# A change to a kernel

A Trainium2 kernel in Tile for eight cores. Each change is traced through the code before it is run; then its result is given, and at the end why.

## The inputs

From the reference program:

~~~python
kernel_name = 'mk_seq_preln_d1_jaxref_r4_509993'
~~~

The reference program's inputs, by name, type and shape, before any split over the cores:

~~~text
L0_attn_x: bfloat16 [4, 1024, 256]
L0_attn_qkv_w: bfloat16 [768, 256]
L0_attn_qkv_b: bfloat16 [768]
L0_attn_proj_w: bfloat16 [256, 256]
L0_attn_proj_b: bfloat16 [256]
L0_ffn_centroids: bfloat16 [8, 256]
L0_ffn_ln_g: bfloat16 [8, 256]
L0_ffn_ln_b: bfloat16 [8, 256]
L0_ffn_w1: bfloat16 [8, 1024, 256]
L0_ffn_b1: bfloat16 [8, 1024]
L0_ffn_w2: bfloat16 [8, 256, 1024]
L0_ffn_b2: bfloat16 [8, 256]
~~~

## The kernel

This version passes the check below.

~~~python
import contextlib
import numpy as np
import concourse.bass as bass
import concourse.tile as tile
from concourse import mybir
from concourse.kernels.custom_comms.mesh import tile_mesh_allgather_device
from concourse.libnrt import PhysicalAddress, get_dma_mask_from_physical, logical_to_physical_core_id
BF = mybir.dt.bfloat16
F32 = mybir.dt.float32
I16 = mybir.dt.int16
ACTF = mybir.ActivationFunctionType
OP = mybir.AluOpType
AX = mybir.AxisListType
P = 128
D = 256
H = 16
S = 1024
Q = 512
E = 8
F = 1024
C = 64
WCOLS = 4360
GROUPS = [list(range(8))]
EPS = 1e-5
SHARD = ("core_a", "core_b", "hbm")
def input_shard_spec():
    return {
        "L0_attn_x": (("core_a", "core_b"), None, None),
        "L0_ffn_w1": (SHARD, None, None),
        "L0_ffn_w2": (SHARD, None, None),
        "L0_ffn_b1": (SHARD, None),
        "L0_ffn_b2": (SHARD, None),
        "L0_ffn_ln_g": (SHARD, None),
        "L0_ffn_ln_b": (SHARD, None),
    }
def _tables():
    import ml_dtypes
    bf = ml_dtypes.bfloat16
    half = 8
    freqs = 1.0 / 10000.0 ** (np.arange(half, dtype=np.float64) / half)
    pos = np.arange(S, dtype=np.float64)
    ang = pos[:, None] * freqs[None, :]
    row = np.zeros((32, S))
    row[0:8] = np.cos(ang).T
    row[8:16] = np.cos(ang).T
    row[16:24] = np.sin(ang).T
    row[24:32] = np.sin(ang).T
    csk = np.tile(row, (4, 1))
    r = np.arange(P)[:, None]
    c = np.arange(64)[None, :]
    capq = np.stack([
        np.concatenate([np.where(r <= 2 * c + p, 1.0, 0.0), csk[:, p::2]], axis=1) for p in range(2)
    ])
    perm = np.zeros((P, 256))
    for h in range(8):
        for r_ in range(16):
            perm[h * 16 + r_, h * 32 + r_] = 1.0
        for r_ in range(8):
            perm[h * 16 + 8 + r_, h * 32 + 16 + r_] = -1.0
            perm[h * 16 + r_, h * 32 + 24 + r_] = 1.0
    ident = np.eye(P)
    dup = np.zeros((P, P))
    lsel = np.zeros((P, 4))
    for j in range(4):
        lsel[32 * j + 16, j] = 1.0
        for r_ in range(32):
            dup[32 * j + r_ % 16, 32 * j + r_] = 1.0
            dup[32 * j + 16 + r_ % 16, 32 * j + r_] = 1.0
    upper = (np.arange(P)[:, None] < np.arange(P)[None, :]).astype(np.float64)
    row0 = np.zeros((P, P))
    row0[0] = 1.0
    off = np.tile(256.0 * np.arange(E), (P, 2))
    ioe = np.tile(8.0 - np.arange(E), (P, 2))
    consta = np.concatenate([ident, perm, dup], axis=1).astype(bf)
    constb = np.concatenate([upper, np.ones((P, P)), row0, lsel, off, ioe], axis=1).astype(bf)
    slots = np.tile((np.arange(E)[:, None] * 256 + np.arange(C)[None, :]).reshape(1, -1), (P, 1)).astype(np.int16)
    return dict(csk=csk.astype(bf), capq=capq.astype(bf), consta=consta, constb=constb, slots=slots)
def kernel(tc: tile.TileContext, ins: dict, outs: list) -> None:
    nc = tc.nc
    out = outs[0]
    T = {k: nc.inline_tensor(v, name="tab_" + k) for k, v in _tables().items()}
    par = nc.sync.snap(nc.sync.partition_id() % 2, min_val=0, max_val=1)
    parq = nc.tensor.snap(nc.tensor.partition_id() % 2, min_val=0, max_val=1)
    x = ins["L0_attn_x"]
    qkv_w = ins["L0_attn_qkv_w"]
    with contextlib.ExitStack() as es:
        cp = es.enter_context(tc.sbuf_pool(name="const", bufs=1))
        wk = es.enter_context(tc.sbuf_pool(name="work", bufs=2))
        pp = es.enter_context(tc.sbuf_pool(name="pexp", bufs=8))
        psS = es.enter_context(tc.psum_pool(name="psS", bufs=2))
        psO = es.enter_context(tc.psum_pool(name="psO", bufs=1))
        psM = es.enter_context(tc.psum_pool(name="psM", bufs=3))
        def sb(shape, dt, name, pool=cp, **kw):
            kw.setdefault("tag", name)
            return pool.tile(shape, dt, name=name, **kw)
        def M(shape=(P, 512), dt=F32):
            return psM.tile(list(shape), dt, name="M")
        xk = sb([P, 8, D], BF, "xk")
        xv = x[0].rearrange("(t p) d -> p t d", p=P)
        nc.sync.dma_start(out=xk[:, 0:4, :], in_=xv[:, 0:4, :])
        wq = sb([P, 6, D], BF, "wq")
        wqv = qkv_w.rearrange("(t p) d -> p t d", p=P)
        nc.scalar.dma_start(out=wq[:, 0:4, :], in_=wqv[:, 0:4, :])
        ca = sb([P, 512], BF, "ca")
        nc.sync.dma_start(out=ca[:], in_=T["consta"][:, :])
        ident, perm, dup = ca[:, 0:128], ca[:, 128:384], ca[:, 384:512]
        csk = sb([P, S], BF, "csk")
        nc.scalar.dma_start(out=csk[:, 0:512], in_=T["csk"][:, 0:512])
        bq = sb([6, P], BF, "bq")
        nc.sync.dma_start(out=bq[:], in_=ins["L0_attn_qkv_b"].rearrange("(t p) -> t p", p=P))
        w1n = sb([P, 8, D], BF, "w1n")
        nc.scalar.dma_start(out=w1n[:], in_=ins["L0_ffn_w1"][0].rearrange("(t p) d -> p t d", p=P))
        capq = sb([P, 64 + Q], BF, "capq")
        nc.sync.dma_start(out=capq[:], in_=T["capq"][bass.ds(par, 1)].rearrange("o p c -> p (o c)"))
        cap, csq = capq[:, 0:64], capq[:, 64:64 + Q]
        nc.scalar.dma_start(out=wq[:, 4:6, :], in_=wqv[:, 4:6, :])
        w2n = sb([P, 2, F], BF, "w2n")
        nc.sync.dma_start(out=w2n[:], in_=ins["L0_ffn_w2"][0].rearrange("(t p) d -> p t d", p=P))
        gb = sb([2, D], BF, "gb")
        nc.sync.dma_start(out=gb[0:1, :], in_=ins["L0_ffn_ln_g"][:, :])
        nc.sync.dma_start(out=gb[1:2, :], in_=ins["L0_ffn_ln_b"][:, :])
        vb = sb([P, D], BF, "vb")
        nc.scalar.dma_start(out=vb[:], in_=ins["L0_attn_qkv_b"][512:768].partition_broadcast(P))
        b1o = sb([8, P], BF, "b1o")
        nc.sync.dma_start(out=b1o[:], in_=ins["L0_ffn_b1"][0].rearrange("(t p) -> t p", p=P))
        b2o = sb([P, D], BF, "b2o")
        nc.sync.dma_start(out=b2o[:], in_=ins["L0_ffn_b2"][0].partition_broadcast(P))
        nc.sync.dma_start(out=xk[:, 4:8, :], in_=xv[:, 4:8, :])
        cb = sb([P, 420], BF, "cb")
        nc.sync.dma_start(out=cb[:], in_=T["constb"][:, :])
        upper, ones, row0 = cb[:, 0:128], cb[:, 128:256], cb[:, 256:384]
        lsel, off, ioe = cb[:, 384:388], cb[:, 388:404], cb[:, 404:420]
        nc.sync.dma_start(out=csk[:, 512:1024], in_=T["csk"][:, 512:1024])
        pw = sb([P, 2, D], BF, "pw")
        nc.sync.dma_start(out=pw[:], in_=ins["L0_attn_proj_w"].rearrange("(t p) d -> p t d", p=P))
        cen = sb([E, D], BF, "cen")
        nc.sync.dma_start(out=cen[:], in_=ins["L0_ffn_centroids"][:, :])
        xq = sb([P, 4, D], BF, "xq")
        nc.sync.dma_start(
            out=xq[:].unsqueeze(2),
            in_=x[0].rearrange("(t p two) d -> p t two d", t=4, p=P, two=2)[:, :, bass.ds(par, 1), :],
        )
        pb = sb([P, D], BF, "pb")
        nc.sync.dma_start(out=pb[:], in_=ins["L0_attn_proj_b"][:].partition_broadcast(P))
        pbr = sb([2, P], BF, "pbr")
        nc.sync.dma_start(out=pbr[:], in_=ins["L0_attn_proj_b"].rearrange("(t p) -> t p", p=P))
        slots = sb([P, 512], I16, "slots")
        nc.sync.dma_start(out=slots[:], in_=T["slots"][:, :])
        warm = sb([P, 1], F32, "warm")
        nc.vector.memset(warm[:], 0.0)
        mhalf = sb([P, 4], F32, "mhalf")
        nc.vector.memset(mhalf[:], -0.5)
        nc.scalar.activation(out=warm[:], in_=warm[:], func=ACTF.Exp)
        v32 = sb([P, 8, H, 32], BF, "v32")
        xT = sb([P, 2, S], BF, "xT")
        xh = sb([P, 8, D], BF, "xh")
        mv = sb([P, 8, 2], F32, "mv")
        wT = sb([P, 2, 2, 512], BF, "wT")
        bT = sb([P, 6], BF, "bT")
        bias = sb([P, 2, 4], F32, "bias")
        k32 = sb([P, 4, S], BF, "k32")
        q32 = sb([P, 4, Q], BF, "q32")
        wvT = sb([P, 2, D], BF, "wvT")
        mine = sb([P, WCOLS], BF, "mine")
        every = sb([P, 8, WCOLS], BF, "every")
        w1r = sb([P, 2, F], BF, "w1r")
        gbT = sb([P, 2, 2], F32, "gbT")
        lnbT = sb([P, 2], BF, "lnbT")
        b1T = sb([P, 8], F32, "b1T")
        b1p = sb([P, 8], BF, "b1p")
        attnT = sb([P, 4, Q], BF, "attnT")
        pwp = sb([P, 2, H, 32], BF, "pwp")
        projT = sb([P, 4, 272], BF, "projT")
        xqT = sb([P, 2, Q], BF, "xqT")
        cT = sb([P, 2, 16], BF, "cT")
        pbT = sb([P, 2], BF, "pbT")
        mv2 = sb([P, 4, 2], F32, "mv2")
        hat = sb([P, 4, D], BF, "hat")
        base = sb([P, 4, D], F32, "base", tag="xk")
        alpha = sb([P, 4], F32, "alpha")
        oh = sb([P, 4, 8], BF, "oh")
        pos = sb([P, 4], F32, "pos")
        sel = sb([P, 4, 512], BF, "sel", tag="w1n")
        selT = sb([P, 2, 4, 256], BF, "selT", tag="xh")
        xg = sb([P, 2, 2, 512], BF, "xg")
        ysb = sb([P, 2, 4, D], BF, "ysb")
        cep = sb([P, 4, D], BF, "cep")
        fin = sb([P, 2, 512], BF, "fin")
        allf = sb([P, 8, 2, 512], BF, "allf")
        nc.vector.memset(v32[:], 0.0)
        nc.gpsimd.memset(v32[:, :, :, 16:17], 1.0)
        nc.gpsimd.memset(pwp[:], 0.0)
        def ln_stats(hf):
            for t in range(4 * hf, 4 * hf + 4):
                st = wk.tile([P, 6], F32, name="st")
                nc.vector.bn_stats(out=st[:], in_=xk[:, t, :])
                nc.vector.bn_aggr(out=mv[:, t, :], in_=st[:])
            r = sb([P, 4], F32, "l1_%d" % hf)
            nc.vector.tensor_scalar(out=r[:], in0=mv[:, 4 * hf:4 * hf + 4, 1], scalar1=EPS, scalar2=None, op0=OP.add)
            nc.gpsimd.tensor_tensor(out=r[:], in0=r[:], in1=mhalf[:], op=OP.pow)
            for tt in range(4):
                t = 4 * hf + tt
                nc.vector.tensor_scalar(out=xh[:, t, :], in0=xk[:, t, :], scalar1=mv[:, t, 0:1],
                                        scalar2=r[:, tt:tt + 1], op0=OP.subtract, op1=OP.mult)
        def ln_T(hf, d):
            ps = M((P, 512), BF)
            for tt in range(4):
                nc.tensor.transpose(out=ps[:, tt * P:(tt + 1) * P], in_=xh[:, 4 * hf + tt, d * P:(d + 1) * P],
                                    identity=ident)
            if d == 1 and hf == 0:
                nc.scalar.copy(out=xT[:, d, hf * 512:(hf + 1) * 512], in_=ps[:])
            else:
                nc.vector.tensor_copy(out=xT[:, d, hf * 512:(hf + 1) * 512], in_=ps[:])
        def qkw(qk):
            ps2 = psS.tile([P, 2, 512], F32, name="S")
            for d in range(2):
                for rt in range(2):
                    nc.tensor.matmul(out=ps2[:, d, rt * 256:(rt + 1) * 256],
                                     lhsT=wq[:, 2 * qk + rt, d * P:(d + 1) * P], rhs=perm, start=True, stop=True)
            nc.scalar.copy(out=wT[:, :, qk, :], in_=ps2[:])
        def qkbias():
            ps = M((P, 6), BF)
            nc.tensor.transpose(out=ps[:], in_=bq[:], identity=ident[0:6, 0:6])
            nc.vector.tensor_copy(out=bT[:], in_=ps[:])
            ps = M((P, 8))
            for qk in range(2):
                for g in range(4):
                    nc.tensor.matmul(out=ps[:, qk * 4 + g:qk * 4 + g + 1], lhsT=perm[:, (g % 2) * P:(g % 2 + 1) * P],
                                     rhs=bT[:, 2 * qk + g // 2:2 * qk + g // 2 + 1], start=True, stop=True)
            nc.vector.tensor_copy(out=bias[:].rearrange("p a b -> p (a b)"), in_=ps[:])
        qtmp = {}
        def do_k(hf, g):
            ps = M()
            for d in range(2):
                nc.tensor.matmul(out=ps[:], lhsT=wT[:, d, 1, g * P:(g + 1) * P],
                                 rhs=xT[:, d, hf * 512:(hf + 1) * 512], start=(d == 0), stop=(d == 1))
            nc.vector.scalar_tensor_tensor(out=k32[:, g, hf * 512:(hf + 1) * 512], in0=ps[:],
                                           scalar=bias[:, 1, g:g + 1], in1=csk[:, hf * 512:(hf + 1) * 512],
                                           op0=OP.add, op1=OP.mult)
        def do_q(hf, g):
            ps = M((P, 2, 256))
            for d in range(2):
                nc.tensor.matmul(out=ps[:, 0, :], lhsT=wT[:, d, 0, g * P:(g + 1) * P],
                                 rhs=xT[:, d, hf * 512:(hf + 1) * 512][:, bass.ds(parq, 256, 2)],
                                 start=(d == 0), stop=(d == 1))
            qt = wk.tile([P, 256], BF, name="qt")
            nc.vector.scalar_tensor_tensor(out=qt[:], in0=ps[:, 0, :], scalar=bias[:, 0, g:g + 1],
                                           in1=csq[:, hf * 256:(hf + 1) * 256], op0=OP.add, op1=OP.mult)
            qtmp[hf, g] = (ps, qt)
        def do_qdup(hf, g):
            ps, qt = qtmp.pop((hf, g))
            nc.tensor.matmul(out=ps[:, 1, :], lhsT=dup, rhs=qt[:], start=True, stop=True)
            nc.vector.tensor_copy(out=q32[:, g, hf * 256:(hf + 1) * 256], in_=ps[:, 1, :])
        def wv():
            ps = M((P, 2, D), BF)
            for d in range(2):
                for rt in range(2):
                    nc.tensor.transpose(out=ps[:, d, rt * P:(rt + 1) * P], in_=wq[:, 4 + rt, d * P:(d + 1) * P],
                                        identity=ident)
            nc.scalar.copy(out=wvT[:], in_=ps[:])
        def do_v(k2):
            ps = M((P, 2, D))
            for i in range(2):
                kt = 2 * k2 + i
                for d in range(2):
                    nc.tensor.matmul(out=ps[:, i, :], lhsT=xT[:, d, kt * P:(kt + 1) * P], rhs=wvT[:, d, :],
                                     start=(d == 0), stop=(d == 1))
            nc.vector.tensor_tensor(out=v32[:, 2 * k2:2 * k2 + 2, :, 0:16],
                                    in0=ps[:].rearrange("p i (h r) -> p i h r", r=16),
                                    in1=vb[:].rearrange("p (h r) -> p h r", r=16).unsqueeze(1).to_broadcast(
                                        [P, 2, H, 16]), op=OP.add)
        def w_small():
            ps = M((P, 12), BF)
            for d in range(2):
                nc.tensor.transpose(out=ps[:, 2 * d:2 * d + 2], in_=gb[:, d * P:(d + 1) * P], identity=ident[0:2, 0:2])
            nc.tensor.transpose(out=ps[:, 4:12], in_=b1o[:], identity=ident[0:8, 0:8])
            nc.vector.tensor_copy(out=gbT[:].rearrange("p a b -> p (a b)"), in_=ps[:, 0:4])
            nc.vector.tensor_copy(out=lnbT[:], in_=ps[:, 0:4].rearrange("p (a b) -> p a b", b=2)[:, :, 1])
            nc.vector.tensor_copy(out=b1T[:], in_=ps[:, 4:12])
        def do_w(i):
            ps = M((P, 8, P), BF)
            pf = ps[:].rearrange("p a b -> p (a b)")
            if i < 2:
                for ft in range(8):
                    nc.tensor.transpose(out=ps[:, ft, :], in_=w1n[:, ft, i * P:(i + 1) * P], identity=ident)
                nc.scalar.copy(out=w1r[:, i, :], in_=pf)
                nc.vector.tensor_scalar(out=mine[:, i * 1024:(i + 1) * 1024], in0=pf, scalar1=gbT[:, i, 0:1],
                                        scalar2=None, op0=OP.mult)
            else:
                for k in range(8):
                    ft, dt = (i - 2) * 4 + k // 2, k % 2
                    nc.tensor.transpose(out=ps[:, k, :], in_=w2n[:, dt, ft * P:(ft + 1) * P], identity=ident)
                if i == 2:
                    nc.scalar.copy(out=mine[:, i * 1024:(i + 1) * 1024], in_=pf)
                else:
                    nc.vector.tensor_copy(out=mine[:, i * 1024:(i + 1) * 1024], in_=pf)
        def w_bias():
            ps = M((P, 8))
            for i in range(16):
                ft, d = i // 2, i % 2
                nc.tensor.matmul(out=ps[:, ft:ft + 1], lhsT=w1r[:, d, ft * P:(ft + 1) * P], rhs=lnbT[:, d:d + 1],
                                 start=(d == 0), stop=(d == 1))
            nc.vector.tensor_tensor(out=b1p[:], in0=ps[:], in1=b1T[:], op=OP.add)
            nc.vector.tensor_scalar(out=mine[:, 4096:4104], in0=b1p[:], scalar1=-1.0, scalar2=None, op0=OP.mult)
            ps = M((P, D))
            for ft in range(8):
                nc.tensor.matmul(out=ps[:], lhsT=b1p[:, ft:ft + 1].to_broadcast([P, P]),
                                 rhs=mine[:, 2048 + ft * 256:2048 + (ft + 1) * 256], start=(ft == 0), stop=(ft == 7))
            nc.vector.tensor_tensor(out=mine[:, 4104:4360], in0=ps[:], in1=b2o[:], op=OP.add)
        ptiles = {}
        def widths(hf, m):
            res = []
            o = 0
            for kt in (2 * m, 2 * m + 1):
                c0 = max(0, 64 * kt - 256 * hf)
                res.append((kt, c0, 256 - c0, o))
                o += 256 - c0
            return res, o
        stiles = {}
        def do_s(u):
            hf, g, m, pr = u
            res, W = widths(hf, m)
            ps = psS.tile([P, 2, 512], F32, name="S")
            for kt, c0, w, o in res:
                for jj in range(2):
                    j = 2 * pr + jj
                    nc.tensor.matmul(out=ps[:, jj, o:o + w],
                                     lhsT=k32[32 * j:32 * j + 32, g, kt * P:(kt + 1) * P],
                                     rhs=q32[32 * j:32 * j + 32, g, hf * 256 + c0:hf * 256 + 256],
                                     start=True, stop=True)
            stiles[u] = ps
        def do_e(u):
            hf, g, m, pr = u
            res, W = widths(hf, m)
            ps = stiles.pop(u)
            pt = pp.tile([P, 2, 512], BF, name="pt")
            nc.scalar.activation(out=pt[:, :, 0:W], in_=ps[:, :, 0:W], func=ACTF.Exp, scale=0.25)
            if 2 * m >= 4 * hf:
                w0 = res[0][2]
                v = pt[:, :, 0:2 * w0].rearrange("p j (b c) -> p j b c", b=2)[:, :, :, 0:64]
                nc.gpsimd.tensor_tensor(out=v, in0=v,
                                        in1=cap.unsqueeze(1).unsqueeze(1).to_broadcast([P, 2, 2, 64]), op=OP.mult)
            ptiles[u] = pt
        otiles = {}
        def do_pv(hf, g, m):
            res, W = widths(hf, m)
            if m == 0:
                otiles[hf, g] = psO.tile([P, 256], F32, name="O")
            o_ = otiles[hf, g]
            pts = [ptiles.pop((hf, g, m, pr)) for pr in range(2)]
            for kt, c0, w, o in res:
                for j in range(4):
                    nc.tensor.matmul(out=o_[32 * j:32 * j + 32, c0:256], lhsT=v32[:, kt, 4 * g + j, :],
                                     rhs=pts[j // 2][:, j % 2, o:o + w], start=(kt == 0), stop=(kt == 4 * hf + 3),
                                     skip_group_check=True)
        ntmp = {}
        def norm_a(hf, g):
            o_ = otiles.pop((hf, g))
            oa = wk.tile([P, 256], BF, name="oa")
            nc.vector.tensor_copy(out=oa[:], in_=o_[:])
            ntmp[hf, g] = oa
        def norm_b(hf, g):
            oa = ntmp[hf, g]
            ps = M((P, 2, 4))
            for qt in range(2):
                nc.tensor.matmul(out=ps[:, qt, :], lhsT=oa[:, qt * P:(qt + 1) * P], rhs=lsel, start=True, stop=True)
            rl = wk.tile([P, 2, 4], BF, name="rl")
            with nc.allow_low_precision("reciprocal of the softmax sum feeds a bf16 product"):
                nc.vector.reciprocal(out=rl[:], in_=ps[:])
            rx = wk.tile([P, 2, 4, 32], BF, name="rx")
            nc.vector.tensor_copy(out=rx[:], in_=rl[:].unsqueeze(3).to_broadcast([P, 2, 4, 32]))
            ntmp[hf, g] = (oa, rx)
        def norm_c(hf, g):
            oa, rx = ntmp.pop((hf, g))
            lb = M((P, 256))
            for qt in range(2):
                nc.tensor.matmul(out=lb[:, qt * P:(qt + 1) * P],
                                 lhsT=rx[:, qt].rearrange("p a b -> p (a b)"), rhs=ident, start=True, stop=True)
            nc.vector.tensor_tensor(out=attnT[:, g, hf * 256:(hf + 1) * 256], in0=oa[:], in1=lb[:], op=OP.mult)
        chl = sb([E, 2, D], BF, "chl")
        def prep_0():
            nc.gpsimd.tensor_copy(out=pwp[:, :, :, 0:16], in_=pw[:].rearrange("p t (h r) -> p t h r", r=16))
            sm = sb([E, 1], F32, "sm")
            nc.vector.tensor_reduce(out=sm[:], in_=cen[:], axis=AX.X, op=OP.add)
            nc.vector.tensor_scalar(out=sm[:], in0=sm[:], scalar1=1.0 / D, scalar2=None, op0=OP.mult)
            cc_ = sb([E, D], F32, "cc_")
            nc.vector.tensor_scalar(out=cc_[:], in0=cen[:], scalar1=sm[:], scalar2=None, op0=OP.subtract)
            nc.vector.tensor_copy(out=chl[:, 0, :], in_=cc_[:])
            nc.vector.tensor_tensor(out=chl[:, 1, :], in0=cc_[:], in1=chl[:, 0, :], op=OP.subtract)
        def prep_T(dt):
            ps = M((P, 4, P), BF)
            for g in range(4):
                nc.tensor.transpose(out=ps[:, g, :],
                                    in_=pwp[:, dt, 4 * g:4 * g + 4, :].rearrange("p a b -> p (a b)"), identity=ident)
            nc.vector.tensor_copy(out=projT[:, :, dt * P:(dt + 1) * P], in_=ps[:])
        def prep_c():
            ps = M((P, 36), BF)
            for d in range(2):
                for i in range(2):
                    nc.tensor.transpose(out=ps[:, d * 16 + i * 8:d * 16 + i * 8 + 8],
                                        in_=chl[:, i, d * P:(d + 1) * P], identity=ident[0:8, 0:8])
            nc.tensor.transpose(out=ps[:, 32:34], in_=pbr[:], identity=ident[0:2, 0:2])
            nc.vector.tensor_copy(out=cT[:].rearrange("p a b -> p (a b)"), in_=ps[:, 0:32])
            nc.vector.tensor_copy(out=pbT[:], in_=ps[:, 32:34])
        def prep_cw():
            ps = M((P, 4, 8))
            for g in range(4):
                for i in range(4):
                    dt, hl = i // 2, i % 2
                    nc.tensor.matmul(out=ps[:, g, :],
                                     lhsT=pwp[:, dt, 4 * g:4 * g + 4, :].rearrange("p a b -> p (a b)"),
                                     rhs=cT[:, dt, hl * 8:hl * 8 + 8], start=(i == 0), stop=(i == 3))
            nc.vector.tensor_copy(out=projT[:, :, 256:264], in_=ps[:])
            nc.vector.tensor_tensor(out=projT[:, :, 264:272], in0=ps[:], in1=projT[:, :, 256:264], op=OP.subtract)
        def prep_x(d):
            ps = M((P, 4, P), BF)
            for t in range(4):
                nc.tensor.transpose(out=ps[:, t, :], in_=xq[:, t, d * P:(d + 1) * P], identity=ident)
            nc.vector.tensor_copy(out=xqT[:, d, :], in_=ps[:].rearrange("p a b -> p (a b)"))
        x2ps = {}
        def proj_pre(t):
            ps = M((P, 272))
            x2ps[t] = ps
            nc.tensor.matmul(out=ps[:, 0:256], lhsT=ident, rhs=xq[:, t, :], start=True, stop=False,
                             skip_group_check=True)
            nc.tensor.matmul(out=ps[:, 0:256], lhsT=row0, rhs=pb[:], start=False, stop=False, skip_group_check=True)
            for d in range(2):
                nc.tensor.matmul(out=ps[:, 256:272], lhsT=xqT[:, d, t * P:(t + 1) * P], rhs=cT[:, d, :],
                                 start=False, stop=False, skip_group_check=True)
                nc.tensor.matmul(out=ps[:, 256:272], lhsT=pbT[:, d:d + 1].to_broadcast([P, P]), rhs=cT[:, d, :],
                                 start=False, stop=False, skip_group_check=True)
        def proj_g(t, g):
            nc.tensor.matmul(out=x2ps[t][:], lhsT=attnT[:, g, t * P:(t + 1) * P], rhs=projT[:, g, :], start=False,
                             stop=(g == 3), skip_group_check=True)
        def proj_n(t, g):
            if ("norm", 0, g) not in done:
                assert any(q[3] == ("norm", 0, g) for q in fq), g
                need(("norm", 0, g))
            proj_g(t, g)
        gt = {}
        iv = ioe.rearrange("p (t e) -> p t e", e=8)
        def gate_a(hf):
            ts = [2 * hf, 2 * hf + 1]
            aff = wk.tile([P, 2, 8], F32, name="aff")
            for i, t in enumerate(ts):
                nc.vector.tensor_reduce(out=aff[:, i, :], in_=x2ps[t][:, 256:272].rearrange("p (a e) -> p e a", a=2),
                                        axis=AX.X, op=OP.add)
            mx = wk.tile([P, 2], F32, name="mx")
            nc.vector.tensor_reduce(out=mx[:], in_=aff[:], axis=AX.X, op=OP.max)
            sc = wk.tile([P, 2, 8], F32, name="sc")
            nc.vector.tensor_tensor(out=sc[:], in0=aff[:], in1=mx[:].unsqueeze(2).to_broadcast([P, 2, 8]), op=OP.is_ge)
            nc.vector.tensor_tensor(out=sc[:], in0=sc[:], in1=iv, op=OP.mult)
            fi = wk.tile([P, 2], F32, name="fi")
            nc.vector.tensor_reduce(out=fi[:], in_=sc[:], axis=AX.X, op=OP.max)
            o2 = oh[:, 2 * hf:2 * hf + 2, :]
            nc.vector.tensor_tensor(out=o2, in0=iv, in1=fi[:].unsqueeze(2).to_broadcast([P, 2, 8]), op=OP.is_equal)
            for t in ts:
                st = wk.tile([P, 6], F32, name="st")
                nc.vector.bn_stats(out=st[:], in_=x2ps[t][:, 0:256])
                nc.vector.bn_aggr(out=mv2[:, t, :], in_=st[:])
            gt[hf] = mx
        def gate_b(hf):
            ts = [2 * hf, 2 * hf + 1]
            mx = gt.pop(hf)
            o2 = oh[:, 2 * hf:2 * hf + 2, :]
            rk = M((P, 2, 8))
            nc.tensor.matmul(out=rk[:], lhsT=ident, rhs=off.rearrange("p (t e) -> p t e", e=8), start=True, stop=False,
                             skip_group_check=True)
            nc.tensor.matmul(out=rk[:], lhsT=upper, rhs=o2, start=False, stop=False, skip_group_check=True)
            nc.tensor.matmul(out=rk[:, 1, :], lhsT=ones, rhs=oh[:, 2 * hf, :], start=False, stop=True,
                             skip_group_check=True)
            var = mv2[:, 2 * hf:2 * hf + 2, 1]
            rh = wk.tile([P, 2], F32, name="rh")
            nc.vector.tensor_scalar(out=rh[:], in0=var, scalar1=1.0 + EPS, scalar2=EPS * EPS, op0=OP.mult, op1=OP.add)
            nc.gpsimd.tensor_tensor(out=rh[:], in0=rh[:], in1=mhalf[:, 0:2], op=OP.pow)
            p8 = wk.tile([P, 2, 8], F32, name="p8")
            nc.vector.tensor_tensor(out=p8[:], in0=rk[:], in1=o2, op=OP.mult)
            nc.vector.tensor_reduce(out=pos[:, 2 * hf:2 * hf + 2], in_=p8[:], axis=AX.X, op=OP.add)
            for t in ts:
                nc.vector.tensor_scalar(out=sel[:, t, :], in0=slots[:], scalar1=pos[:, t:t + 1], scalar2=None,
                                        op0=OP.is_equal)
            for i, t in enumerate(ts):
                nc.vector.tensor_scalar(out=hat[:, t, :], in0=x2ps[t][:, 0:256], scalar1=mv2[:, t, 0:1],
                                        scalar2=rh[:, i:i + 1], op0=OP.subtract, op1=OP.mult)
            rr = wk.tile([P, 2], F32, name="rr")
            nc.vector.tensor_scalar(out=rr[:], in0=var, scalar1=EPS, scalar2=None, op0=OP.add)
            nc.gpsimd.tensor_tensor(out=rr[:], in0=rr[:], in1=mhalf[:, 0:2], op=OP.pow)
            th = wk.tile([P, 2], F32, name="th")
            nc.gpsimd.tensor_tensor(out=th[:], in0=mx[:], in1=rr[:], op=OP.mult)
            mr = wk.tile([P, 2], F32, name="mr")
            nc.gpsimd.tensor_tensor(out=mr[:], in0=mv2[:, 2 * hf:2 * hf + 2, 0], in1=rr[:], op=OP.mult)
            r1 = wk.tile([P, 2], F32, name="r1")
            nc.gpsimd.tensor_scalar(out=r1[:], in0=rr[:], scalar1=1.0, scalar2=None, op0=OP.add)
            for i, t in enumerate(ts):
                nc.vector.tensor_scalar(out=base[:, t, :], in0=x2ps[t][:, 0:256], scalar1=r1[:, i:i + 1],
                                        scalar2=mr[:, i:i + 1], op0=OP.mult, op1=OP.subtract)
            gt[hf] = th
        def gate_alpha(hf):
            th = gt.pop(hf)
            nc.scalar.activation(out=th[:], in_=th[:], func=ACTF.Tanh, scale=0.5)
            nc.gpsimd.tensor_scalar(out=alpha[:, 2 * hf:2 * hf + 2], in0=th[:], scalar1=0.5, scalar2=0.5, op0=OP.mult,
                                    op1=OP.add)
        def gather(hf, d):
            ps = M()
            for i in range(2):
                t = 2 * hf + i
                nc.tensor.matmul(out=ps[:], lhsT=hat[:, t, d * P:(d + 1) * P], rhs=sel[:, t, :],
                                 start=(i == 0), stop=(i == 1))
            if hf == 1 and d == 1:
                nc.scalar.copy(out=xg[:, hf, d, :], in_=ps[:])
            else:
                nc.vector.tensor_copy(out=xg[:, hf, d, :], in_=ps[:])
        def mkselT(hf):
            ps = psM.tile([P, 4, 256], BF, name="M")
            for pr in range(4):
                for i in range(2):
                    nc.tensor.transpose(out=ps[:, pr, i * P:(i + 1) * P],
                                        in_=sel[:, 2 * hf + i, pr * P:(pr + 1) * P], identity=ident)
            if hf == 1:
                nc.scalar.copy(out=selT[:, hf], in_=ps[:])
            else:
                nc.vector.tensor_copy(out=selT[:, hf], in_=ps[:])
        hts = {}
        def ffn1(hf, e):
            if hf == 1 and e % 2 == 0:
                ps = psS.tile([P, 8, C], F32, name="S")
            else:
                ps = M((P, 8, C))
            for f in range(8):
                for d in range(2):
                    nc.tensor.matmul(out=ps[:, f, :],
                                     lhsT=every[:, e, d * 1024 + f * P:d * 1024 + (f + 1) * P],
                                     rhs=xg[:, hf, d, e * C:(e + 1) * C], start=(d == 0), stop=(d == 1))
            ht = wk.tile([P, 8, C], BF, name="ht", bufs=4)
            nc.vector.tensor_tensor(out=ht[:], in0=ps[:],
                                    in1=every[:, e, 4096:4104].unsqueeze(2).to_broadcast([P, 8, C]), op=OP.max)
            hts[hf, e] = ht
        def ffn2(hf, pr):
            ps = psO.tile([P, D], F32, name="O") if hf == 1 else M((P, D))
            h2 = [hts.pop((hf, 2 * pr + i)) for i in range(2)]
            for f in range(8):
                for i in range(2):
                    nc.tensor.matmul(out=ps[64 * i:64 * i + 64, :], lhsT=h2[i][:, f, :],
                                     rhs=every[:, 2 * pr + i, 2048 + f * 256:2048 + (f + 1) * 256],
                                     start=(f == 0), stop=(f == 7), skip_group_check=True)
            nc.vector.tensor_tensor(out=ysb[:, hf, pr, :], in0=ps[:], in1=cep[:, pr, :], op=OP.add)
        def mkcep():
            ev = every[:, :, 4104:4360].rearrange("p (r two) d -> p two r d", two=2)
            for i in range(2):
                nc.vector.tensor_copy(out=cep[64 * i:64 * i + 64], in_=ev[64 * i:64 * i + 64, i])
        def combine(hf, i):
            t = 2 * hf + i
            ps = M((P, D))
            for pr in range(4):
                nc.tensor.matmul(out=ps[:], lhsT=selT[:, hf, pr, i * P:(i + 1) * P], rhs=ysb[:, hf, pr, :],
                                 start=(pr == 0), stop=(pr == 3))
            nc.vector.scalar_tensor_tensor(out=fin[:, hf, i * D:(i + 1) * D], in0=ps[:], scalar=alpha[:, t:t + 1],
                                           in1=base[:, t, :], op0=OP.mult, op1=OP.add)
        def store(hf):
            ov = out.rearrange("b (t q two) d -> b q two t d", t=4, q=P, two=2)
            for b in range(4):
                for p2 in range(2):
                    c = 2 * b + p2
                    src = fin[:, hf, :] if c == 0 else allf[:, c, hf, :]
                    eng = nc.sync
                    eng.dma_start(out=ov[b][:, p2, 2 * hf:2 * hf + 2, :],
                                  in_=src.rearrange("p (t d) -> p t d", t=2))
        from collections import deque
        fq = deque()
        done = set()
        def add(cost, fn, *a, tag=None):
            fq.append((cost, fn, a, tag))
        def run1():
            c, fn, a, tag = fq.popleft()
            fn(*a)
            done.add(tag)
            return c
        def pump(b):
            while fq and b > 0:
                b -= run1()
        def need(tag):
            while tag not in done and fq:
                run1()
        units = [(0, g, m, pr) for g in range(4) for m in range(2) for pr in range(2)]
        units += [(1, g, m, pr) for g in range(4) for m in range(4) for pr in range(2)]
        ln_stats(0)
        with tc.manual_schedule(engines={mybir.EngineType.PE, mybir.EngineType.Activation}):
            qkw(1)
            qkw(0)
            qkbias()
            ln_T(0, 0)
            ln_T(0, 1)
            do_k(0, 0)
            do_q(0, 0)
            do_qdup(0, 0)
            wv()
            do_s(units[0])
            do_s(units[1])
            ln_stats(1)
            add(.3, do_v, 0)
            add(.3, do_v, 1, tag="vA")
            add(.1, w_small)
            for g in range(1, 4):
                add(.45, do_k, 0, g)
                add(.22, do_q, 0, g)
                add(.11, do_qdup, 0, g, tag=("qk", 0, g))
                if g == 1:
                    for i in range(4):
                        add(.45, do_w, i)
                    add(.3, w_bias)
                    def gath():
                        tile_mesh_allgather_device(tc, every[:], mine[:], "R p f -> S p R f", replica_groups=GROUPS)
                    add(.0, gath)
                if g == 2:
                    add(.22, ln_T, 1, 0)
                    add(.22, ln_T, 1, 1)
            for g in range(4):
                add(.45, do_k, 1, g)
                add(.22, do_q, 1, g)
                add(.11, do_qdup, 1, g, tag=("qk", 1, g))
                if g == 0:
                    add(.3, do_v, 2)
                    add(.3, do_v, 3, tag="vB")
                    add(.0, prep_0)
                    add(.22, prep_T, 0)
                    add(.22, prep_T, 1)
                    add(.1, prep_c)
                    add(.2, prep_x, 0)
                    add(.2, prep_x, 1)
                    add(.3, prep_cw)
                if g == 1:
                    for t in range(2):
                        add(.3, proj_pre, t)
                        for gg in range(4):
                            add(.11, proj_n, t, gg)
                    add(0., gate_a, 0)
            add(.1, gate_b, 0)
            add(0., gate_alpha, 0)
            add(0., mkcep)
            for d in range(2):
                add(.43, gather, 0, d)
            add(.43, mkselT, 0)
            for pr in range(4):
                add(.43, ffn1, 0, 2 * pr)
                add(.43, ffn1, 0, 2 * pr + 1)
                if pr > 0:
                    add(.86, ffn2, 0, pr - 1)
            add(.86, ffn2, 0, 3)
            add(.43, combine, 0, 0)
            add(.43, combine, 0, 1)
            pend = []
            def flush(k):
                while len(pend) > k:
                    hf, g, m = pend.pop(0)
                    if hf == 0 and g == 0:
                        need("vA")
                    if hf == 1 and g == 0 and m == 2:
                        need("vB")
                    do_pv(hf, g, m)
                    if m == (1 if hf == 0 else 3):
                        norm_a(hf, g)
                        if (hf, g) != (1, 3):
                            i = min(1, len(fq))
                            fq.insert(i, (.1, norm_b, (hf, g), None))
                            fq.insert(min(i + 2, len(fq)), (.1, norm_c, (hf, g), ("norm", hf, g)))
            for n, u in enumerate(units):
                do_e(u)
                if n == 16:
                    flush(0)
                if n + 2 < len(units):
                    v = units[n + 2]
                    if v[2] == 0 and v[3] == 0 and v[:2] != (0, 0):
                        need(("qk", v[0], v[1]))
                    do_s(v)
                if u[3] == 1:
                    pend.append(u[:3])
                    flush(1)
                pump(.35)
            flush(0)
            while fq:
                run1()
            for t in (2, 3):
                proj_pre(t)
                for gg in range(3):
                    proj_g(t, gg)
            norm_b(1, 3)
            norm_c(1, 3)
            for t in (2, 3):
                proj_g(t, 3)
            gate_a(1)
            gate_b(1)
            for d in range(2):
                gather(1, d)
            mkselT(1)
            gate_alpha(1)
            ffn1(1, 0)
            ffn1(1, 1)
            for pr in range(4):
                if pr < 3:
                    ffn1(1, 2 * pr + 2)
                    ffn1(1, 2 * pr + 3)
                ffn2(1, pr)
            combine(1, 0)
            combine(1, 1)
        with tc.collective(replica_groups=GROUPS, shared_outs=[allf[:]], sems=2) as cc:
            for hf in range(2):
                for arm in tc.SwitchCoreId([mybir.EngineType.Pool, mybir.EngineType.SP], n=128):
                    rank = arm.logical % 8
                    if rank == 0:
                        n = 0
                        for r in range(1, 8):
                            src = logical_to_physical_core_id(arm.logical + r)
                            n += get_dma_mask_from_physical(src, arm.pa.phys).bit_count()
                        if hf == 0:
                            cc.wait_entry_barrier(synchronizes=[allf[:]])
                        cc.wait_inc(cc.sems[hf], n, acquire=[allf[:, :, hf, :]])
                        store(hf)
                    else:
                        dst = logical_to_physical_core_id(arm.logical - rank)
                        pa = PhysicalAddress.from_phys(dst)
                        cc.remote_dma(allf[:, rank, hf, :], fin[:, hf, :], remote_sem=cc.sems[hf], pid=pa.pnc,
                                      routing_id=pa.rid, dma_engine_mask=get_dma_mask_from_physical(arm.pa.phys, dst))
~~~

## The check

Each version is built for the chip and then run in the instruction-level simulator with its race detector on. The run must end, and the outputs must be finite and agree with the reference within bounds. A version can fail by a data race, a semaphore race, a deadlock, NaN or inf, wrong values, a read of memory that it has not written, or a refusal by the build. The simulator fills memory that was never written with NaN and refuses most reads of bytes that still belong to an earlier tile. Tile gives a tile its slot at its first write; tiles of one tag take their slots in the order in which the code first writes them, while other ready work may be reordered; a deadlock over slots is found when the kernel is built.

## Change 1, to the kernel above

~~~diff
--- before.py
+++ after.py
@@ -95,6 +95,10 @@
             return pool.tile(shape, dt, name=name, **kw)
         def M(shape=(P, 512), dt=F32):
             return psM.tile(list(shape), dt, name="M")
+        warm = sb([P, 1], F32, "warm")
+        nc.vector.memset(warm[:], 0.0)
+        mhalf = sb([P, 4], F32, "mhalf")
+        nc.vector.memset(mhalf[:], -0.5)
         xk = sb([P, 8, D], BF, "xk")
         xv = x[0].rearrange("(t p) d -> p t d", p=P)
         nc.sync.dma_start(out=xk[:, 0:4, :], in_=xv[:, 0:4, :])
@@ -104,33 +108,33 @@
         ca = sb([P, 512], BF, "ca")
         nc.sync.dma_start(out=ca[:], in_=T["consta"][:, :])
         ident, perm, dup = ca[:, 0:128], ca[:, 128:384], ca[:, 384:512]
-        csk = sb([P, S], BF, "csk")
-        nc.scalar.dma_start(out=csk[:, 0:512], in_=T["csk"][:, 0:512])
         bq = sb([6, P], BF, "bq")
         nc.sync.dma_start(out=bq[:], in_=ins["L0_attn_qkv_b"].rearrange("(t p) -> t p", p=P))
         w1n = sb([P, 8, D], BF, "w1n")
         nc.scalar.dma_start(out=w1n[:], in_=ins["L0_ffn_w1"][0].rearrange("(t p) d -> p t d", p=P))
+        gb = sb([2, D], BF, "gb")
+        nc.sync.dma_start(out=gb[0:1, :], in_=ins["L0_ffn_ln_g"][:, :])
+        nc.sync.dma_start(out=gb[1:2, :], in_=ins["L0_ffn_ln_b"][:, :])
+        b1o = sb([8, P], BF, "b1o")
+        nc.sync.dma_start(out=b1o[:], in_=ins["L0_ffn_b1"][0].rearrange("(t p) -> t p", p=P))
+        csk = sb([P, S], BF, "csk")
+        nc.sync.dma_start(out=csk[:, 0:512], in_=T["csk"][:, 0:512])
         capq = sb([P, 64 + Q], BF, "capq")
         nc.sync.dma_start(out=capq[:], in_=T["capq"][bass.ds(par, 1)].rearrange("o p c -> p (o c)"))
         cap, csq = capq[:, 0:64], capq[:, 64:64 + Q]
-        nc.scalar.dma_start(out=wq[:, 4:6, :], in_=wqv[:, 4:6, :])
+        nc.sync.dma_start(out=wq[:, 4:6, :], in_=wqv[:, 4:6, :])
+        vb = sb([P, D], BF, "vb")
+        nc.sync.dma_start(out=vb[:], in_=ins["L0_attn_qkv_b"][512:768].partition_broadcast(P))
+        nc.sync.dma_start(out=xk[:, 4:8, :], in_=xv[:, 4:8, :])
         w2n = sb([P, 2, F], BF, "w2n")
         nc.sync.dma_start(out=w2n[:], in_=ins["L0_ffn_w2"][0].rearrange("(t p) d -> p t d", p=P))
-        gb = sb([2, D], BF, "gb")
-        nc.sync.dma_start(out=gb[0:1, :], in_=ins["L0_ffn_ln_g"][:, :])
-        nc.sync.dma_start(out=gb[1:2, :], in_=ins["L0_ffn_ln_b"][:, :])
-        vb = sb([P, D], BF, "vb")
-        nc.scalar.dma_start(out=vb[:], in_=ins["L0_attn_qkv_b"][512:768].partition_broadcast(P))
-        b1o = sb([8, P], BF, "b1o")
-        nc.sync.dma_start(out=b1o[:], in_=ins["L0_ffn_b1"][0].rearrange("(t p) -> t p", p=P))
+        nc.sync.dma_start(out=csk[:, 512:1024], in_=T["csk"][:, 512:1024])
         b2o = sb([P, D], BF, "b2o")
         nc.sync.dma_start(out=b2o[:], in_=ins["L0_ffn_b2"][0].partition_broadcast(P))
-        nc.sync.dma_start(out=xk[:, 4:8, :], in_=xv[:, 4:8, :])
         cb = sb([P, 420], BF, "cb")
         nc.sync.dma_start(out=cb[:], in_=T["constb"][:, :])
         upper, ones, row0 = cb[:, 0:128], cb[:, 128:256], cb[:, 256:384]
         lsel, off, ioe = cb[:, 384:388], cb[:, 388:404], cb[:, 404:420]
-        nc.sync.dma_start(out=csk[:, 512:1024], in_=T["csk"][:, 512:1024])
         pw = sb([P, 2, D], BF, "pw")
         nc.sync.dma_start(out=pw[:], in_=ins["L0_attn_proj_w"].rearrange("(t p) d -> p t d", p=P))
         cen = sb([E, D], BF, "cen")
@@ -146,11 +150,6 @@
         nc.sync.dma_start(out=pbr[:], in_=ins["L0_attn_proj_b"].rearrange("(t p) -> t p", p=P))
         slots = sb([P, 512], I16, "slots")
         nc.sync.dma_start(out=slots[:], in_=T["slots"][:, :])
-        warm = sb([P, 1], F32, "warm")
-        nc.vector.memset(warm[:], 0.0)
-        mhalf = sb([P, 4], F32, "mhalf")
-        nc.vector.memset(mhalf[:], -0.5)
-        nc.scalar.activation(out=warm[:], in_=warm[:], func=ACTF.Exp)
         v32 = sb([P, 8, H, 32], BF, "v32")
         xT = sb([P, 2, S], BF, "xT")
         xh = sb([P, 8, D], BF, "xh")
@@ -183,13 +182,10 @@
         sel = sb([P, 4, 512], BF, "sel", tag="w1n")
         selT = sb([P, 2, 4, 256], BF, "selT", tag="xh")
         xg = sb([P, 2, 2, 512], BF, "xg")
-        ysb = sb([P, 2, 4, D], BF, "ysb")
+        ysb = sb([P, 2, 4, D], BF, "ysb", tag="w1r")
         cep = sb([P, 4, D], BF, "cep")
         fin = sb([P, 2, 512], BF, "fin")
         allf = sb([P, 8, 2, 512], BF, "allf")
-        nc.vector.memset(v32[:], 0.0)
-        nc.gpsimd.memset(v32[:, :, :, 16:17], 1.0)
-        nc.gpsimd.memset(pwp[:], 0.0)
         def ln_stats(hf):
             for t in range(4 * hf, 4 * hf + 4):
                 st = wk.tile([P, 6], F32, name="st")
@@ -198,6 +194,10 @@
             r = sb([P, 4], F32, "l1_%d" % hf)
             nc.vector.tensor_scalar(out=r[:], in0=mv[:, 4 * hf:4 * hf + 4, 1], scalar1=EPS, scalar2=None, op0=OP.add)
             nc.gpsimd.tensor_tensor(out=r[:], in0=r[:], in1=mhalf[:], op=OP.pow)
+            lnr[hf] = r
+        lnr = {}
+        def ln_xh(hf):
+            r = lnr[hf]
             for tt in range(4):
                 t = 4 * hf + tt
                 nc.vector.tensor_scalar(out=xh[:, t, :], in0=xk[:, t, :], scalar1=mv[:, t, 0:1],
@@ -356,7 +356,7 @@
         ntmp = {}
         def norm_a(hf, g):
             o_ = otiles.pop((hf, g))
-            oa = wk.tile([P, 256], BF, name="oa")
+            oa = wk.tile([P, 256], BF, name="oa", bufs=5)
             nc.vector.tensor_copy(out=oa[:], in_=o_[:])
             ntmp[hf, g] = oa
         def norm_b(hf, g):
@@ -577,74 +577,95 @@
             return c
         def pump(b):
             while fq and b > 0:
+                if fq[0][1] is norm_b and fq[0][2] not in ntmp:
+                    break
                 b -= run1()
         def need(tag):
             while tag not in done and fq:
                 run1()
         units = [(0, g, m, pr) for g in range(4) for m in range(2) for pr in range(2)]
         units += [(1, g, m, pr) for g in range(4) for m in range(4) for pr in range(2)]
-        ln_stats(0)
-        with tc.manual_schedule(engines={mybir.EngineType.PE, mybir.EngineType.Activation}):
+        EN = mybir.EngineType
+        with tc.manual_schedule(engines={EN.PE, EN.Activation, EN.DVE, EN.Pool}):
+            nc.scalar.activation(out=warm[:], in_=warm[:], func=ACTF.Exp)
+            nc.gpsimd.memset(v32[:], 0.0)
+            nc.gpsimd.memset(v32[:, :, :, 16:17], 1.0)
             qkw(1)
+            ln_stats(0)
             qkw(0)
             qkbias()
+            w_small()
+            ln_xh(0)
             ln_T(0, 0)
             ln_T(0, 1)
+            do_q(0, 0)
             do_k(0, 0)
-            do_q(0, 0)
             do_qdup(0, 0)
-            wv()
+            do_w(0)
             do_s(units[0])
             do_s(units[1])
-            ln_stats(1)
+            wv()
+            do_q(0, 1)
+            do_k(0, 1)
+            do_qdup(0, 1)
+            done.add(("qk", 0, 1))
+            nc.gpsimd.memset(pwp[:], 0.0)
             add(.3, do_v, 0)
             add(.3, do_v, 1, tag="vA")
-            add(.1, w_small)
-            for g in range(1, 4):
-                add(.45, do_k, 0, g)
-                add(.22, do_q, 0, g)
-                add(.11, do_qdup, 0, g, tag=("qk", 0, g))
-                if g == 1:
-                    for i in range(4):
-                        add(.45, do_w, i)
-                    add(.3, w_bias)
-                    def gath():
-                        tile_mesh_allgather_device(tc, every[:], mine[:], "R p f -> S p R f", replica_groups=GROUPS)
-                    add(.0, gath)
-                if g == 2:
-                    add(.22, ln_T, 1, 0)
-                    add(.22, ln_T, 1, 1)
+            add(.22, do_q, 0, 2)
+            add(.45, do_k, 0, 2)
+            add(.11, do_qdup, 0, 2, tag=("qk", 0, 2))
+            add(.45, do_w, 1)
+            add(0., ln_stats, 1)
+            add(.22, do_q, 0, 3)
+            add(.45, do_k, 0, 3)
+            add(0., ln_xh, 1)
+            add(.11, do_qdup, 0, 3, tag=("qk", 0, 3))
+            add(.45, do_w, 2)
+            add(.22, ln_T, 1, 0)
+            add(.22, ln_T, 1, 1)
+            add(.45, do_w, 3)
+            def gath():
+                tile_mesh_allgather_device(tc, every[:], mine[:], "R p f -> S p R f", replica_groups=GROUPS)
             for g in range(4):
+                add(.22, do_q, 1, g)
                 add(.45, do_k, 1, g)
-                add(.22, do_q, 1, g)
                 add(.11, do_qdup, 1, g, tag=("qk", 1, g))
                 if g == 0:
+                    add(.5, w_bias)
+                    add(.0, gath)
                     add(.3, do_v, 2)
                     add(.3, do_v, 3, tag="vB")
                     add(.0, prep_0)
-                    add(.22, prep_T, 0)
-                    add(.22, prep_T, 1)
-                    add(.1, prep_c)
+                    for gg in range(4):
+                        add(.1, norm_b, 0, gg)
+                        add(.1, norm_c, 0, gg, tag=("norm", 0, gg))
+                        if gg == 0:
+                            add(.22, prep_T, 0)
+                        if gg == 1:
+                            add(.22, prep_T, 1)
+                        if gg == 2:
+                            add(.1, prep_c)
                     add(.2, prep_x, 0)
+                    add(.3, prep_cw)
                     add(.2, prep_x, 1)
-                    add(.3, prep_cw)
                 if g == 1:
                     for t in range(2):
                         add(.3, proj_pre, t)
                         for gg in range(4):
-                            add(.11, proj_n, t, gg)
+                            add(.11, proj_g, t, gg)
                     add(0., gate_a, 0)
             add(.1, gate_b, 0)
             add(0., gate_alpha, 0)
-            add(0., mkcep)
             for d in range(2):
                 add(.43, gather, 0, d)
             add(.43, mkselT, 0)
+            add(0., mkcep)
             for pr in range(4):
                 add(.43, ffn1, 0, 2 * pr)
+                if pr > 0:
+                    add(.43, ffn2, 0, pr - 1)
                 add(.43, ffn1, 0, 2 * pr + 1)
-                if pr > 0:
-                    add(.86, ffn2, 0, pr - 1)
             add(.86, ffn2, 0, 3)
             add(.43, combine, 0, 0)
             add(.43, combine, 0, 1)
@@ -659,7 +680,7 @@
                     do_pv(hf, g, m)
                     if m == (1 if hf == 0 else 3):
                         norm_a(hf, g)
-                        if (hf, g) != (1, 3):
+                        if hf == 1 and g < 3:
                             i = min(1, len(fq))
                             fq.insert(i, (.1, norm_b, (hf, g), None))
                             fq.insert(min(i + 2, len(fq)), (.1, norm_c, (hf, g), ("norm", hf, g)))
~~~

### Trace

1. The hunks in order.
 - `warm` and `mhalf` memsets move to the front.
 - Loads are reordered: `csk` first half, `wq[:, 4:6]` and `vb` go from `nc.scalar` to `nc.sync`; `gb`, `b1o`, `xk[:, 4:8]` and `csk` second half come earlier.
 - The `warm` Exp and the `v32`, `pwp` memsets leave the front; the `v32` zeroing goes from DVE to Pool.
 - `ysb` takes `tag="w1r"` (pool `const`, bufs 1).
 - `ln_stats` is split; `ln_xh` takes the normalisation through `lnr`.
 - `oa` gets `bufs=5`.
 - `pump` gains a break on `norm_b`.
 - The manual schedule now covers PE, Activation, DVE and Pool. The prologue and queue are rebuilt: `do_q` before `do_k`, half-0 norms queued explicitly, `proj_n` replaced by `proj_g`, `mkcep` moved, `ffn2` interleaved differently.
 - `flush` inserts norms only for `hf == 1 and g < 3`.

2. Load order. Does each load still write the name its readers use? `gb` rows 0 and 1, `b1o`, both `csk` halves, both `xk` halves, `wq[:, 4:6, :]` and `vb` are each written once with unchanged slices. Tile tracks the RAW edges, so a later load only delays readers. No transposing DMA appears. This closes.

3. Memsets. Is `v32` column 16 still 1.0? `nc.gpsimd.memset(v32[:], 0.0)` is followed by `nc.gpsimd.memset(v32[:, :, :, 16:17], 1.0)`, overlapping writes that Tile orders. Columns 0:16 come from `do_v`, later in the code. `pwp` is zeroed in the prologue, and `prep_0` writes columns 0:16 from the queue afterwards. The values survive.

4. `ysb` on tag `w1r`. Sizes: `w1r` is 2·1024·2 = 4096 bytes and `ysb` is 2·4·256·2 = 4096 bytes. The last reader of `w1r` is `w_bias`, queued at g == 0 of the half-1 loop. The first writer of `ysb` is `ffn2(0, 0)`, queued much later. The release therefore needs only earlier instructions. SBUF falls by 4096 bytes and `oa` adds three 512-byte slots, so space does not grow.

5. The `ln_stats` split. `ln_stats(0)` sets `lnr[0]`, then `ln_xh(0)` reads it; `add(0., ln_stats, 1)` precedes `add(0., ln_xh, 1)`, which precedes `ln_T, 1, 0`. `lnr = {}` runs before any call. The writers of `mv` and `r` come first.

6. `w_small` and `do_w(0)`. `gbT` is written by `w_small()` before `do_w(0)` reads `gbT[:, 0, 0:1]`. `w_bias` is queued after `do_w` 1, 2 and 3 and before `gath`, so `mine` is complete when gathered. This holds.

7. Queue keys. Can `norm_b(0, gg)` run before `norm_a`? `pump` breaks when `fq[0][2] not in ntmp`. `need` has no such guard. At n = 14, `need(("qk", 1, 0))` stops at the half-1 g == 0 `do_qdup`, before the norms. "vB" also lies before them. At n = 22, v = units[24] = (1,1,0,0), so `need(("qk", 1, 1))` runs all four half-0 norms; `flush(0)` at n == 16 has already run `do_pv(0,3,1)` and `norm_a(0,3)`. No KeyError. Up to four `oa` tiles wait at once, and five slots cover that.

8. PSUM tag `M`. `psM` has bufs=3; with `psS` at 2·4096 bytes (4 banks) and `psO` at 1 bank, all 8 banks are used. Who holds an `M` tile across queue entries? `do_q` stores `(ps, qt)` in `qtmp`, and `do_qdup` writes and reads `ps[:, 1, :]`, so that tile lives until `do_qdup`. `proj_pre(t)` stores `x2ps[t]`, last read in `gate_b` by the `hat` and `base` instructions.

9. First trips. Prologue: `do_q(0,0)` holds 1, `do_k(0,0)` takes 1 and frees it after its `scalar_tensor_tensor`, then `do_qdup(0,0)` frees the other. The peak is 2, so it fits. Queue entries (0,2), (0,3) and (1,0) likewise peak at 2, and older one-function tiles drain on DVE or Activation instructions already issued.

10. Middle trip, half 1, g = 1. `do_q(1,1)`, `do_k(1,1)` and `do_qdup(1,1)` run before `proj_pre(0)`, again peaking at 2. Then `proj_pre, 0`, four `proj_g`, `proj_pre, 1`, four `proj_g` and `gate_a, 0` leave `x2ps[0]` and `x2ps[1]` live. `gate_a` only reads them.

11. Next trip, g = 2. The queue holds `add(.22, do_q, 1, g)`, `add(.45, do_k, 1, g)`, `add(.11, do_qdup, 1, g, ...)`. `do_q(1,2)` takes the third slot and keeps it. `do_k(1,2)` then executes `ps = M()` and its first matmul needs a fourth slot. Can one of the three be freed first? `x2ps[0]` and `x2ps[1]` wait for `add(.1, gate_b, 0)`, which is queued after the whole `for g in range(4)` loop. The `do_q` tile waits for the `dup` matmul of `do_qdup(1,2)`, behind `do_k(1,2)`.

12. Could reordering rescue this? PE is in the `manual_schedule` set, so the `dup` matmul stays behind the `do_k` matmul on PE; tiles of one tag also take slots in the order of their first writes. `gate_b` needs DVE, but DVE is now also in manual order: the `do_k(1,2)` `scalar_tensor_tensor` stands before `gate_b(0)` there and needs the `do_k` matmul. `gate_b` itself also has a PE matmul into another `M` tile behind the blocked one. Every release lies behind the blocked instruction.

13. Does the run-time queue change that order? `pump`, `need` and `run1` all pop from the left. The half-1 `norm_b`/`norm_c` inserts only add entries; one falling between `do_q` and `do_qdup` would ask for still more `M` tiles. In the code before the change `do_k(1,2)` came first: it took the third slot, freed it, and then `do_q(1,2)` took it, for a peak of 3. The swap alone makes the peak 4, and g = 3 repeats it.

14. Remaining places. `mkcep` follows `gath` and precedes the `ffn2` that reads `cep`. `ffn2(0, pr-1)` comes after both `ffn1` of pair pr-1, so `hts` has both keys; three `ht` tiles live of 4. `proj_g(t, gg)` reads `attnT[:, gg]` for half 0 after all four `norm_c`. No other fault appears.

15. Weighing. The slot cycle at `do_k(1,2)` arises on every schedule and does not depend on data or timing. Four live `M` tiles meet three banks, with the releases behind the waiting PE matmul. Slot deadlocks are found at build, before any simulated value exists. The forecast is a deadlock reported while the kernel is built.

Verdict before the run: it deadlocks (chance of passing: 4 in 100).

### Result

The version deadlocked.

~~~text
concourse.bass_interp.DeadlockException: Deadlock detected!
Tile M_919 (needed by I-920, InstMatmult from kernel.py::235) is waiting for a slot of tag 'M' (without tag= or offset=, a tile's tag is its name) of pool 'psM' (bufs=3); all of that tag's slots are held by M_827, M_862, M_898.
If the tiles on a line above must be live at the same time, raise bufs= for their tag or give some of them another tag.
Core 0, ins I-921, InstMatmult from kernel.py::235 deadlocked waiting for instruction I-920, InstMatmult from kernel.py::235 to start in instruction I-921
Core 0, ins I-922, InstTensorScalarPtr from kernel.py::237 deadlocked waiting for instruction I-921, InstMatmult from kernel.py::235 to complete in instruction I-922
Core 0, ins I-926, InstMatmult from kernel.py::327 deadlocked waiting for instruction I-921, InstMatmult from kernel.py::235 to start in instruction I-926
Core 0, ins I-927, InstMatmult from kernel.py::327 deadlocked waiting for instruction I-926, InstMatmult from kernel.py::327 to start in instruction I-927
Core 0, ins I-928, InstMatmult from kernel.py::327 deadlocked waiting for instruction I-926, InstMatmult from kernel.py::327 to start in instruction I-928
Core 0, ins I-930, InstMatmult from kernel.py::252 deadlocked waiting for instruction I-929, InstMatmult from concourse/kernels
~~~

## Trying a fix

Step 11 found this fault. M_919, wanted by matmul I-920 of `do_k(1, 2)`, is its fourth tile; M_827 and M_862 are `x2ps[0]` and `x2ps[1]`, and M_898 is the `do_q(1, 2)` tile. I-930, line 252, is the `dup` matmul that frees M_898.

~~~diff
--- before.py
+++ after.py
@@ -629,6 +629,6 @@
                 tile_mesh_allgather_device(tc, every[:], mine[:], "R p f -> S p R f", replica_groups=GROUPS)
             for g in range(4):
+                add(.45, do_k, 1, g)
                 add(.22, do_q, 1, g)
-                add(.45, do_k, 1, g)
                 add(.11, do_qdup, 1, g, tag=("qk", 1, g))
                 if g == 0:
~~~

With `do_k` first, it frees the third `M` slot before `do_q` takes it, and `do_qdup` follows at once, so the peak is 3. By the queue's costs, `gate_b(0)` runs at n = 24, before the first half-1 norm is inserted at n = 25, so no inserted norm meets a held pair. `S`, `ht`, `oa` and shared `w1r` still fit. A fault in the four-engine manual order, hidden by the build failure, is the remaining risk. Chance of passing: 85 in 100.

The patched version passed the check.

The run confirms that one swap in the half-1 loop cures the cycle; the patched version was not run on a chip. It gives up `do_q` before `do_k` in half 1, also for g = 0 and 1, where two live tiles leave room. Half 0 keeps the new order. The cause says the `dup` matmul "frees M_898"; the `q32` copy after it does. The queue counts in the forecast were not printed by the run.

## Why change 1 failed

The rule is that of the pool: a request beyond `bufs` needs a release that does not itself wait, through data, slots or fixed engine order, on that request. It comes from `psM` with bufs=3 and from `manual_schedule`, which now holds DVE as well as PE. Before the change, the half-1 loop queued `do_k` ahead of `do_q`, so `do_k` returned its slot before `do_q` kept one, and the peak stayed at 3.

On a chip. The build stops while the instructions are being ordered, so no program exists and nothing reaches a chip.

The trace in hindsight. Steps 11 and 12 decided it and hold: the request of `do_k(1, 2)` has no release ahead of it in PE or DVE order. Step 13 named the swap, and reversing that alone passes. The exact trip, g = 2, follows from the order of the queue; the message does not print it. The result settles the doubt in step 12, whether reordering could rescue the build: it could not. The places cleared in step 14 are supported by the patched version, which leaves them unchanged. Step 7 reaches a right conclusion by a wrong count. By the queue's costs, `pump` has run the half-1 g = 0 `do_qdup` by n = 8 and the four half-0 norms between n = 10 and n = 16, so the calls of `need` at n = 14 and n = 22 run nothing. At most two `oa` tiles wait at once, not four. No second fault was named.

To carry over. When a queue of functions in fixed engine order is rearranged, recount the live tiles of each shared tag at every allocation, including tiles kept in dictionaries across entries, and check that any request beyond `bufs` has a release that does not wait on it, through data, slots or engine order.
